# A change to a kernel

A Trainium2 kernel in Tile for eight cores. Each change is traced through the code before it is run; then its result is given, and at the end why.

## The inputs

From the reference program:

~~~python
kernel_name = 'mk_cond_resid_d2_seqx_r8_57bb48'
~~~

The reference program's inputs, by name, type and shape, before any split over the cores:

~~~text
x: bfloat16 [128, 32, 128]
cond_8: bfloat16 [128, 8]
L0_cond_W_base: bfloat16 [128, 128]
L0_cond_b_base: bfloat16 [128]
L0_cond_As: bfloat16 [8, 16, 128]
L0_cond_Bs: bfloat16 [8, 128, 16]
L1_cond_skill_gate: bfloat16 [8, 128, 512]
L1_cond_skill_up: bfloat16 [8, 128, 512]
L1_cond_skill_down: bfloat16 [8, 512, 128]
L1_cond_shared_gate: bfloat16 [128, 512]
L1_cond_shared_up: bfloat16 [128, 512]
L1_cond_shared_down: bfloat16 [512, 128]
~~~

## The kernel

This version passes the check below.

~~~python
import ml_dtypes
import numpy as np
import concourse.bass as bass
import concourse.tile as tile
from concourse import mybir
from concourse.dve_ops import TENSOR_TENSOR_REDUCE
from concourse.masks import make_identity
BF = mybir.dt.bfloat16
F32 = mybir.dt.float32
I32 = mybir.dt.int32
U32 = mybir.dt.uint32
U16 = mybir.dt.uint16
ACT = mybir.ActivationFunctionType
ALU = mybir.AluOpType
AX = mybir.AxisListType
ET = mybir.EngineType
R8 = ("core_a", "core_b", "hbm")
NS = 129
def input_shard_spec():
    return {"x": (R8, None, None), "cond_8": (R8, None)}
def _table():
    t = np.zeros((16, 193), np.float32)
    t[:, 177:193] = np.eye(16)
    for s in range(16):
        t[s, 0:128] = 8.0 * ((np.arange(128) % 16) == s)
        t[s, 128:144] = s < np.arange(16)
        t[s, 128 + s] = -100.0
        t[s, 144] = 2.0 * s
    t[:, 145:153] = np.arange(8)
    t[:, 153:161] = 16 * np.arange(8) + 100
    t[:, 161:177] = np.arange(16) - 100
    return t.astype(ml_dtypes.bfloat16)
def kernel(tc: tile.TileContext, ins: dict, outs: list) -> None:
    nc = tc.nc
    out = outs[0]
    x, cond = ins["x"], ins["cond_8"]
    table = nc.inline_tensor(_table(), name="route_table")
    with (
        tc.sbuf_pool(name="const", bufs=1) as cp,
        tc.sbuf_pool(name="wts", bufs=1) as wp,
        tc.sbuf_pool(name="act", bufs=1) as ap,
        tc.sbuf_pool(name="work", bufs=3) as kp,
        tc.psum_pool(name="pg", bufs=3) as pg,
        tc.psum_pool(name="pu", bufs=2) as pu,
        tc.psum_pool(name="py", bufs=1) as py,
        tc.manual_schedule(),
    ):
        xtok = ap.tile([128, 4, 128], BF, name="xtok")
        nc.sync.dma_start(out=xtok[:].rearrange("p j f -> p (j f)"),
                          in_=x[:, :, :].rearrange("s t f -> (s t f)").rearrange("(p f) -> p f", p=128))
        as_ = cp.tile([128, 128], BF, name="as_")
        nc.sync.dma_start(out=as_[:], in_=ins["L0_cond_As"][:, :, :].rearrange("e r c -> (e r) c"))
        cond16 = cp.tile([16, 8], BF, name="cond16")
        nc.scalar.dma_start(out=cond16[:], in_=cond[:, :])
        bs = cp.tile([128, 8, 16], BF, name="bs")
        nc.scalar.dma_start(out=bs[:], in_=ins["L0_cond_Bs"][:, :, :].rearrange("e o r -> o e r"))
        nc.scalar.preload_act_table(ACT.Gelu_apprx_tanh)
        ct = cp.tile([16, 193], BF, name="ct")
        nc.gpsimd.dma_start(out=ct[:], in_=table[:, :])
        ident = cp.tile([128, 128], BF, name="ident")
        make_identity(nc, ident[:])
        wb = cp.tile([128, 128], BF, name="wb")
        nc.gpsimd.dma_start(out=wb[:], in_=ins["L0_cond_W_base"][:, :])
        bb = cp.tile([128, 1], BF, name="bb")
        nc.gpsimd.dma_start(out=bb[:], in_=ins["L0_cond_b_base"][:].rearrange("(p o) -> p o", o=1))
        sg = wp.tile([128, 512], BF, name="sg")
        su = wp.tile([128, 512], BF, name="su")
        sd = wp.tile([128, 4, 128], BF, name="sd")
        WG = [wp.tile([128, 2, 512], BF, name=f"wg{j}") for j in range(4)]
        WU = [wp.tile([128, 2, 512], BF, name=f"wu{j}") for j in range(4)]
        WD = [wp.tile([128, 2, 4, 128], BF, name=f"wd{j}") for j in range(4)]
        def ldg(t, n, j):
            nc.sync.dma_start(out=t[j][:], in_=ins[n][2 * j:2 * j + 2].rearrange("e h i -> h e i"))
        def ldd(j):
            nc.sync.dma_start(out=WD[j][:].rearrange("p e c h -> p e (c h)"),
                              in_=ins["L1_cond_skill_down"][2 * j:2 * j + 2].rearrange("e (p c) h -> p e (c h)", c=4))
        nc.sync.dma_start(out=sg[:], in_=ins["L1_cond_shared_gate"][:, :])
        ldg(WG, "L1_cond_skill_gate", 0)
        nc.sync.dma_start(out=su[:], in_=ins["L1_cond_shared_up"][:, :])
        ldg(WU, "L1_cond_skill_up", 0)
        nc.sync.dma_start(out=sd[:], in_=ins["L1_cond_shared_down"][:, :].rearrange("(p c) h -> p c h", c=4))
        ldd(0)
        for j in range(1, 4):
            ldg(WG, "L1_cond_skill_gate", j)
            ldg(WU, "L1_cond_skill_up", j)
            ldd(j)
        zz = cp.tile([128, 512], BF, name="zz")
        nc.vector.memset(zz[:], 0.0)
        oneb = cp.tile([16, 128], BF, name="oneb")
        nc.vector.memset(oneb[:], 1.0)
        onef = cp.tile([16, 128], F32, name="onef")
        nc.vector.memset(onef[:], 1.0)
        xbuf = ap.tile([128, 512 + 512 + 1024 + 1024], BF, name="xbuf")
        nc.gpsimd.memset(xbuf[:, 0:512].bitcast(F32), 0.0)
        nc.gpsimd.memset(xbuf[:, 2048:3072].bitcast(F32), 0.0)
        x1T = xbuf[:, 512:1024]
        xw = xbuf[:, 1024:2048].rearrange("p (k f) -> p k f", k=2)
        YP, YR, YE = 776 * 2, NS * 16, 520 * 2
        yall = ap.tile([128, YP + 2 * YR + YE], BF, name="yall")
        nc.vector.memset(yall[:, 0:YP].bitcast(F32), 0.0)
        nc.vector.memset(yall[:, YP + 2 * YR:].bitcast(F32), 0.0)
        nc.gpsimd.memset(yall[:, YP:YP + 2 * YR].bitcast(F32), 0.0)
        ybuf = [yall[:, YP + YR * h:YP + YR * h + YR] for h in range(2)]
        wm = py.tile([128, 512], F32, name="wm", tag="y")
        def warm(n, w=512):
            for i in range(n):
                nc.tensor.matmul(wm[:, 0:w], lhsT=zz[:, 0:128], rhs=zz[:, 0:w], start=True, stop=True)
        warm(4)
        warm(1, 256)
        regs = {}
        for en, vs in ((nc.tensor, (1, 2, 4, 8, 32)), (nc.scalar, (1, 2, 4, 256)), (nc.vector, (1, 4, 256))):
            regs[en.engine] = {v: en.to_reg(v) for v in vs}
        cf = cp.tile([16, 8], F32, name="cf")
        nc.vector.tensor_copy(cf[:], cond16[:])
        crep = cp.tile([16, 8, 16], BF, name="crep")
        nc.vector.tensor_copy(crep[:], cond16[:].unsqueeze(2).to_broadcast([16, 8, 16]))
        m8 = cp.tile([16, 8], F32, name="m8")
        nc.vector.max(out=m8[:], in_=cf[:])
        ix = cp.tile([16, 8], U32, name="ix")
        nc.vector.max_index(out=ix[:], in_max=m8[:], in_values=cf[:])
        dd = cp.tile([16, 2], F32, name="dd")
        nc.vector.tensor_sub(dd[:, 0:1], m8[:, 0:1], m8[:, 1:2])
        nc.vector.tensor_sub(dd[:, 1:2], m8[:, 1:2], m8[:, 0:1])
        ixf = cp.tile([16, 2], F32, name="ixf")
        nc.vector.tensor_copy(ixf[:], ix[:, 0:2])
        tp = pg.tile([128, 4, 128], BF, name="tp", tag="g")
        for j in range(4):
            nc.tensor.transpose(tp[:, j, :], xtok[:, j, :], ident[:])
        pr = pg.tile([128, 512], F32, name="pr", tag="g")
        nc.tensor.matmul(pr[:, 16:32], lhsT=crep[:].rearrange("s e r -> s (e r)"), rhs=ident[0:16, 0:16], start=True, stop=True)
        tq = pg.tile([128, 3, 128], BF, name="tq", tag="g")
        l0w = cp.tile([128, 3, 128], BF, name="l0w")
        nc.tensor.transpose(tq[:, 0, :], as_[:], ident[:])
        xT = ap.tile([128, 128, 4], BF, name="xT")
        nc.vector.tensor_copy(xT[:, 0:64, :].rearrange("p t j -> p j t"), tp[:, :, 0:64])
        nc.scalar.copy(xT[:, 64:128, :].rearrange("p t j -> p j t"), tp[:, :, 64:128])
        nc.vector.tensor_copy(l0w[:, 0, :], tq[:, 0, :])
        xTh = [xT[:, 64 * i:64 * i + 64, :].rearrange("p t j -> p (t j)") for i in range(2)]
        mk = cp.tile([16, 2, 8], BF, name="mk")
        nc.vector.tensor_tensor(out=mk[:], in0=ct[:, 145:153].unsqueeze(1).to_broadcast([16, 2, 8]),
                                in1=ixf[:].unsqueeze(2).to_broadcast([16, 2, 8]), op=ALU.is_equal)
        w2 = cp.tile([128, 16], F32, name="w2")
        nc.vector.tensor_scalar_mul(w2[:], pr[:, 16:32], 2.0)
        mm = cp.tile([16, 8], BF, name="mm")
        nc.vector.tensor_add(mm[:], mk[:, 0, :], mk[:, 1, :])
        ph = [pu.tile([128, 2, 512], F32, name=f"ph{i}", tag="u") for i in range(2)]
        warm(1, 256)
        nc.tensor.transpose(tq[:, 1, :], bs[:].rearrange("o e r -> o (e r)"), ident[:])
        nc.scalar.copy(l0w[:, 1, :], tq[:, 1, :])
        for i in range(2):
            nc.tensor.matmul(ph[i][:, 0, 0:256], lhsT=l0w[:, 0, :], rhs=xTh[i], start=True, stop=True)
        nc.tensor.matmul(pr[0:16, 0:8], lhsT=ct[:, 128:144], rhs=mm[:], start=True, stop=True)
        nc.tensor.matmul(pr[:, 8:16], lhsT=oneb[:], rhs=mm[:], start=True, stop=True)
        nc.tensor.transpose(tq[:, 2, :], wb[:], ident[:])
        nc.scalar.copy(l0w[:, 2, :], tq[:, 2, :])
        th = cp.tile([16, 2], F32, name="th")
        nc.scalar.activation(out=th[:], in_=dd[:], func=ACT.Tanh, scale=0.5)
        bbf = cp.tile([128, 1], F32, name="bbf")
        nc.scalar.copy(bbf[:], bb[:])
        hts = ap.tile([128, 16, 32], BF, name="hts")
        for i in range(2):
            nc.vector.tensor_tensor(out=hts[:, 8 * i:8 * i + 8, :], in0=ph[i][:, 0, 0:256].rearrange("p (s t) -> p s t", t=32),
                                    in1=w2[:, 8 * i:8 * i + 8].unsqueeze(2).to_broadcast([128, 8, 32]), op=ALU.mult)
        oo = cp.tile([16, 8, 16], BF, name="oo")
        nc.vector.tensor_tensor(out=oo[:], in0=pr[0:16, 0:8].unsqueeze(2).to_broadcast([16, 8, 16]),
                                in1=ct[:, 161:177].unsqueeze(1).to_broadcast([16, 8, 16]), op=ALU.is_equal)
        kv = cp.tile([16, 8, 2], BF, name="kv")
        s2f = cp.tile([16, 1], F32, name="s2f")
        nc.vector.tensor_copy(s2f[:], ct[:, 144:145])
        nc.vector.tensor_copy(kv[:, :, 0], ct[:, 144:145].to_broadcast([16, 8]))
        nc.vector.tensor_scalar(out=kv[:, :, 1], in0=mk[:, 1, :], scalar1=32.0, scalar2=s2f[:], op0=ALU.mult, op1=ALU.add)
        cnt = cp.tile([1, 24], I32, name="cnt")
        nc.vector.tensor_scalar(out=cnt[:, 0:8], in0=pr[0:1, 8:16], scalar1=1.0, scalar2=None, op0=ALU.max)
        nc.vector.tensor_scalar(out=cnt[:, 8:16], in0=pr[0:1, 8:16], scalar1=1.0, scalar2=16.0, op0=ALU.max, op1=ALU.mult)
        nc.vector.tensor_scalar(out=cnt[:, 16:24], in0=pr[0:1, 8:16], scalar1=1.0, scalar2=64.0, op0=ALU.max, op1=ALU.mult)
        wk = cp.tile([16, 2], F32, name="wk")
        nc.vector.tensor_scalar(out=wk[:], in0=th[:], scalar1=0.5, scalar2=0.5, op0=ALU.mult, op1=ALU.add)
        wd_ = cp.tile([16, 2, 16], F32, name="wd_")
        nc.vector.tensor_tensor(out=wd_[:], in0=ct[:, 177:193].unsqueeze(1).to_broadcast([16, 2, 16]),
                                in1=wk[:].unsqueeze(2).to_broadcast([16, 2, 16]), op=ALU.mult)
        for i in range(2):
            o = ph[i][:, 1, 0:256]
            nc.tensor.matmul(o, lhsT=ident[:], rhs=xTh[i], start=True, stop=False)
            nc.tensor.matmul(o, lhsT=l0w[:, 2, :], rhs=xTh[i], start=False, stop=False)
            nc.tensor.matmul(o, lhsT=l0w[:, 1, :], rhs=hts[:, 8 * i:8 * i + 8, :].rearrange("p s t -> p (s t)"), start=False, stop=True)
            nc.scalar.activation(out=x1T[:, 256 * i:256 * i + 256], in_=o, func=ACT.Identity, bias=bbf[:], scale=1.0)
        pi = py.tile([128, 512], F32, name="pi", tag="y")
        for e in range(8):
            nc.tensor.matmul(pi[0:16, 16 + 2 * e:18 + 2 * e], lhsT=oo[:, e, :], rhs=kv[:, e, :], start=True, stop=True)
        xl = cp.tile([16, 2, 8], BF, name="xl")
        nc.vector.tensor_copy(xl[:].rearrange("r k e -> r e k"), pi[0:16, 16:32].rearrange("r (e k) -> r e k", k=2))
        nc.tensor.matmul(pi[:, 0:16], lhsT=ct[:, 0:128], rhs=xl[:].rearrange("r k e -> r (k e)"), start=True, stop=True)
        nc.tensor.matmul(pi[:, 32:64], lhsT=onef[:], rhs=wd_[:].rearrange("s k t -> s (k t)"), start=True, stop=True)
        xi = cp.tile([128, 2, 8], U16, name="xi")
        nc.vector.tensor_copy(xi[:].rearrange("p k e -> p (k e)"), pi[:, 0:16])
        wkb = cp.tile([128, 2, 16], F32, name="wkb")
        nc.vector.tensor_copy(wkb[:].rearrange("p k s -> p (k s)"), pi[:, 32:64])
        for k in range(2):
            nc.vector.tensor_tensor(out=xw[:, k, :].rearrange("p (s t) -> p s t", t=32), in0=x1T.rearrange("p (s t) -> p s t", t=32),
                                    in1=wkb[:, k, :].unsqueeze(2).to_broadcast([128, 16, 32]), op=ALU.mult)
        xs = ap.tile([128, 2, 8, 16, 32], BF, name="xs")
        def xgather(j, v):
            src = x1T if v == 0 else xbuf[:, 1024:2048]
            nc.gpsimd.indirect_copy(xs[:, v, 2 * j:2 * j + 2].rearrange("p e s t -> p (e s t)").bitcast(F32).rearrange("p (n t) -> p n t", t=16),
                                    src.bitcast(F32).rearrange("p (s t) -> p s t", t=16), xi[:, v, 2 * j:2 * j + 2], i_know_this_is_slow=True)
        for j in range(4):
            xgather(j, 0)
            xgather(j, 1)
        sr = cp.tile([16, 8], F32, name="sr")
        nc.vector.tensor_add(sr[:], pr[0:16, 0:8], ct[:, 153:161])
        pd = cp.tile([16, 2, 8], F32, name="pd")
        nc.vector.tensor_tensor(out=pd[:], in0=mk[:], in1=sr[:].unsqueeze(1).to_broadcast([16, 2, 8]), op=ALU.mult)
        sid = cp.tile([16, 2], BF, name="sid")
        with nc.allow_low_precision(reason="slot ids are integers below 128: exact in bf16"):
            nc.vector.tensor_reduce(out=sid[:], in_=pd[:], axis=AX.X, op=ALU.add)
        ciA = cp.tile([128, 2], U16, name="ciA")
        ciB = cp.tile([128, 2], U16, name="ciB")
        def combine_lists():
            nc.tensor.matmul(pi[:, 64:66], lhsT=ct[:, 0:128], rhs=sid[:], start=True, stop=True)
            nc.vector.tensor_scalar(out=ciA[:], in0=pi[:, 64:66], scalar1=768.0, scalar2=None, op0=ALU.min)
            nc.vector.tensor_scalar(out=ciB[:], in0=pi[:, 64:66], scalar1=-760.0, scalar2=0.0, op0=ALU.add, op1=ALU.max)
        def loads(eng_type, lo, hi):
            _, vals = nc.values_load_multi_w_load_instructions(
                cnt[0:1, lo:hi], engines=[eng_type], min_val=1, max_val=1024,
                skip_runtime_bounds_check_because="counts are clamped to 1..16 where they are computed")
            return vals
        pe_r, pe_o, ac_i, ac_o, ac_y, dv_i, dv_o = [], [], [], [], [], [], []
        def pe_shapes():
            r = regs[ET.PE]
            pc = loads(ET.PE, 0, 16)
            for e in range(0, 8, 2):
                sr_ = [nc.tensor.shape_register(2 * e + i) for i in range(4)]
                one = (r[1], r[1])
                nc.tensor.move_shape(sr_, [sh for d in range(2) for sh in (
                    [(r[1], r[2]), (r[4], r[8]), (r[32], pc[e + d]), one], [(r[1], pc[8 + e + d]), one, one, one])])
                pe_r.extend([sr_[0], sr_[2]])
                pe_o.extend([sr_[1], sr_[3]])
        def act_shapes():
            r = regs[ET.Activation]
            acv = loads(ET.Activation, 8, 16)
            for e in range(8):
                sr_ = [nc.scalar.shape_register(3 * e + i) for i in range(3)]
                one = (r[1], r[1])
                nc.scalar.move_shape(sr_, [[(r[1], acv[e]), (r[256], r[2]), one, one], [(r[4], acv[e]), (r[1], r[2]), one, one], [(r[1], acv[e]), one, one, one]])
                ac_i.append(sr_[0])
                ac_o.append(sr_[1])
                ac_y.append(sr_[2])
        def dve_shapes():
            r = regs[ET.DVE]
            dvv = loads(ET.DVE, 8, 24)
            for e in range(0, 8, 2):
                rg = [nc.vector.shape_register(2 * e + i) for i in range(4)]
                one = (r[1], r[1])
                nc.vector.move_shape(rg, [sh for d in range(2) for sh in (
                    [(r[256], r[4]), (r[1], dvv[e + d]), one, one], [(r[1], dvv[8 + e + d]), one, one, one])])
                dv_i.extend([rg[0], rg[2]])
                dv_o.extend([rg[1], rg[3]])
        hs = ap.tile([128, 4, 512], BF, name="hs")
        act_shapes()
        dve_shapes()
        x1v = x1T.rearrange("p (t h j) -> p h j t", h=2, j=2)
        hsv = hs[:].rearrange("p c (t h j) -> p c h j t", h=2, j=2)
        fin = {}
        def base_mm(h):
            fin[h] = pg.tile([128, 2, 128], F32, name=f"fin{h}", tag="g")
            for j in range(2):
                nc.tensor.matmul(fin[h][:, j, :], lhsT=x1v[:, h, j], rhs=ident[:], start=(j == 0), stop=False, skip_group_check=True)
                for c in range(4):
                    nc.tensor.matmul(fin[h][:, j, :], lhsT=hsv[:, c, h, j], rhs=sd[:, c, :], start=False, stop=False, skip_group_check=True)
        units = [("s", 0), ("s", 1)] + [(e, h) for e in range(8) for h in range(2)]
        G, U, GE, HH, Y = {}, {}, {}, {}, {}
        def rhs(i, v):
            e, h = units[i]
            return xs[:, v, e].rearrange("p s (q h j) -> p h s q j", h=2, j=2)[:, h].shape_from_register(pe_r[e])
        def mm_g(i, cc):
            e, h = units[i]
            G[i, cc] = pg.tile([128, 2, 256], F32, name="g_e", tag="g")
            if e == "s":
                nc.tensor.matmul(G[i, cc][:].rearrange("p k f -> p (k f)"), lhsT=sg[:, bass.ds(2 * h + cc, 128, step=4)], rhs=x1T, start=True, stop=True)
                return
            for k in range(2):
                nc.tensor.matmul(G[i, cc][:, k, :].shape_from_register(pe_o[e]), lhsT=WG[e // 2][:, e % 2, bass.ds(2 * cc + k, 128, step=4)],
                                 rhs=rhs(i, 0), start=True, stop=True)
        def mm_u(i):
            e, h = units[i]
            U[i] = pu.tile([128, 4, 256], F32, name="u_e", tag="u")
            if e == "s":
                for k in range(2):
                    nc.tensor.matmul(U[i][:, 2 * k:2 * k + 2, :].rearrange("p k f -> p (k f)"), lhsT=su[:, bass.ds(2 * h + k, 128, step=4)], rhs=x1T, start=True, stop=True)
                return
            for c in range(4):
                nc.tensor.matmul(U[i][:, c, :].shape_from_register(pe_o[e]), lhsT=WU[e // 2][:, e % 2, bass.ds(c, 128, step=4)],
                                 rhs=rhs(i, 1), start=True, stop=True)
        def gelu(i, cc):
            e, h = units[i]
            if cc == 0:
                GE[i] = kp.tile([128, 256, 4], BF, name="ge_e", tag="ge")
            if e == "s":
                nc.scalar.activation(out=GE[i][:].rearrange("p f c -> p (f c)")[:, 512 * cc:512 * cc + 512],
                                     in_=G[i, cc][:].rearrange("p k f -> p (k f)"), func=ACT.Gelu_apprx_tanh)
                return
            nc.scalar.activation(out=GE[i][:, :, 2 * cc:2 * cc + 2].rearrange("p f k -> p k f").shape_from_register(ac_o[e]),
                                 in_=G[i, cc][:].shape_from_register(ac_i[e]), func=ACT.Gelu_apprx_tanh)
        def mul(i):
            e, h = units[i]
            if e == "s":
                nc.vector.tensor_tensor(out=hs[:, 2 * h:2 * h + 2, :].rearrange("p c f -> p (c f)"), in0=GE[i][:].rearrange("p f c -> p (f c)"),
                                        in1=U[i][:].rearrange("p c f -> p (c f)"), op=ALU.mult)
                return
            HH[i] = kp.tile([128, 4, 256], BF, name="hh", tag="hh")
            nc.vector.custom_op(TENSOR_TENSOR_REDUCE, out=HH[i][:].rearrange("p c f -> p f c").shape_from_register(dv_i[e]),
                                in0=U[i][:].rearrange("p c f -> p f c").shape_from_register(dv_i[e]),
                                in1=GE[i][:].rearrange("p f c -> p (f c)").shape_from_register(dv_o[e]), s0=0.0, s1=1.0)
        def mm_d(i):
            e, h = units[i]
            if e == "s":
                return
            for c in range(4):
                nc.tensor.matmul(yps[:, h, :].shape_from_register(pe_o[e]), lhsT=WD[e // 2][:, e % 2, c, :],
                                 rhs=HH[i][:, c, :].shape_from_register(pe_o[e]), start=(c == 0), stop=(c == 3))
        def yev(i):
            e, h = units[i]
            if e == "s":
                return
            o = 16 * (16 * e + (1 if e >= 6 else 0))
            nc.scalar.activation(out=ybuf[h][:, o:o + 256].shape_from_register(ac_y[e]), in_=yps[:, h, :].shape_from_register(ac_y[e]), func=ACT.Identity)
        yg = [ap.tile([128, 2, 32, 16], BF, name=f"yg{h}") for h in range(2)]
        def ygather(h, b):
            sl = ybuf[h][:, 1536 * b:1552 + 512 * b]
            nc.gpsimd.indirect_copy(yg[h][:, b].rearrange("p n t -> p (n t)").bitcast(F32).rearrange("p (n t) -> p n t", t=8),
                                    sl.bitcast(F32).rearrange("p (s t) -> p s t", t=8), (ciB if b else ciA)[:], i_know_this_is_slow=True)
        def combine(h, b):
            v = yg[h][:, b].rearrange("p (k s) (q j) -> p k j (s q)", k=2, j=2)
            for j in range(2):
                for k in range(2):
                    nc.tensor.matmul(fin[h][:, j, :], lhsT=v[:, k, j], rhs=ident[:], start=False, stop=(b == 1 and k == 1), skip_group_check=True)
        n = len(units)
        mm_g(0, 0)
        mm_g(0, 1)
        mm_u(0)
        mm_g(1, 0)
        mm_u(1)
        mm_g(1, 1)
        combine_lists()
        pe_shapes()
        yps = py.tile([128, 2, 256], F32, name="yps", tag="y")
        mm_g(2, 0)
        for i in range(n):
            for cc in range(2):
                gelu(i, cc)
            if i >= 2:
                yev(i - 2)
            mul(i)
            if i + 2 < n:
                mm_g(i + 2, 1)
            mm_d(i)
            if i + 2 < n:
                mm_u(i + 2)
            if i + 3 < n:
                mm_g(i + 3, 0)
            if units[i] == (6, 1):
                ygather(0, 0)
                ygather(1, 0)
                base_mm(0)
            if units[i] == (7, 0):
                base_mm(1)
                combine(0, 0)
                combine(1, 0)
        yev(n - 2)
        yev(n - 1)
        osb = ap.tile([128, 2, 256], BF, name="osb")
        every = [ap.tile([128, 8, 256], BF, name=f"every{h}") for h in range(2)]
        for h in range(2):
            ygather(h, 1)
            combine(h, 1)
            nc.vector.tensor_copy(osb[:, h, 0:128], fin[h][:, 0, :])
            nc.scalar.copy(osb[:, h, 128:256], fin[h][:, 1, :])
        with tc.collective(replica_groups=[list(range(8))], shared_outs=[every[0][:], every[1][:]], sems=2) as cc:
            for h in range(2):
                cc.remote_dma_broadcast_einops(every[h][:], osb[:, h, :], remote_sem=cc.sems[h], repeat="R p f -> S p R f")
            for h in range(2):
                cc.wait_inc(cc.sems[h], 16, acquire=[every[h][:]])
        ov = out[:, :, :].rearrange("b t f -> (b t f)").rearrange("(r p h f) -> h p r f", r=8, p=128, h=2)
        for h in range(2):
            nc.sync.dma_start(out=ov[h], in_=every[h][:])
~~~

## The check

Each version is built for the chip and then run in the instruction-level simulator with its race detector on. The run must end, and the outputs must be finite and agree with the reference within bounds. A version can fail by a data race, a semaphore race, a deadlock, NaN or inf, wrong values, a read of memory that it has not written, or a refusal by the build. The simulator fills memory that was never written with NaN and refuses most reads of bytes that still belong to an earlier tile. Tile gives a tile its slot at its first write; tiles of one tag take their slots in the order in which the code first writes them, while other ready work may be reordered; a deadlock over slots is found when the kernel is built. The race detector takes semaphore waits and drains, with what follows from them, as order. Queue order serves between TensorE's matmuls and transposes, except in the row-tile case below; on another engine it does not order a compute instruction's write after an earlier compute instruction's read, whatever the distance. It also counts as data races, when nothing orders them, two engines on one PSUM bank and 32-partition quadrant, reads included; two matmuls from different row tiles of one tiling mode into one bank and quadrant; and two Pool instructions in which different Q7 cores both read or both write the same 16 partitions, the cores being counted from each operand's start partition. A wait on an engine's compute instruction covers its earlier compute instructions. Most reads of SBUF or PSUM bytes last written under another tensor's name are refused, padding included.

## Change 1, to the kernel above

~~~diff
--- before.py
+++ after.py
@@ -40,9 +40,8 @@
         tc.sbuf_pool(name="wts", bufs=1) as wp,
         tc.sbuf_pool(name="act", bufs=1) as ap,
         tc.sbuf_pool(name="work", bufs=3) as kp,
-        tc.psum_pool(name="pg", bufs=3) as pg,
+        tc.psum_pool(name="pg", bufs=4) as pg,
         tc.psum_pool(name="pu", bufs=2) as pu,
-        tc.psum_pool(name="py", bufs=1) as py,
         tc.manual_schedule(),
     ):
         xtok = ap.tile([128, 4, 128], BF, name="xtok")
@@ -95,13 +94,15 @@
         nc.gpsimd.memset(xbuf[:, 2048:3072].bitcast(F32), 0.0)
         x1T = xbuf[:, 512:1024]
         xw = xbuf[:, 1024:2048].rearrange("p (k f) -> p k f", k=2)
-        YP, YR, YE = 776 * 2, NS * 16, 520 * 2
-        yall = ap.tile([128, YP + 2 * YR + YE], BF, name="yall")
-        nc.vector.memset(yall[:, 0:YP].bitcast(F32), 0.0)
-        nc.vector.memset(yall[:, YP + 2 * YR:].bitcast(F32), 0.0)
-        nc.gpsimd.memset(yall[:, YP:YP + 2 * YR].bitcast(F32), 0.0)
-        ybuf = [yall[:, YP + YR * h:YP + YR * h + YR] for h in range(2)]
-        wm = py.tile([128, 512], F32, name="wm", tag="y")
+        ypad0 = ap.tile([128, 776 * 2], BF, name="ypad0")
+        yA = [ap.tile([128, 97 * 16], BF, name=f"yA{h}") for h in range(2)]
+        yB = [ap.tile([128, 33 * 16], BF, name=f"yB{h}") for h in range(2)]
+        ypad1 = ap.tile([128, 776 * 2], BF, name="ypad1")
+        nc.vector.memset(ypad0[:].bitcast(F32), 0.0)
+        for t in yB + yA:
+            nc.gpsimd.memset(t[:].bitcast(F32), 0.0)
+        nc.gpsimd.memset(ypad1[:].bitcast(F32), 0.0)
+        wm = pu.tile([128, 1024], F32, name="wm", tag="u")
         def warm(n, w=512):
             for i in range(n):
                 nc.tensor.matmul(wm[:, 0:w], lhsT=zz[:, 0:128], rhs=zz[:, 0:w], start=True, stop=True)
@@ -144,14 +145,19 @@
         mm = cp.tile([16, 8], BF, name="mm")
         nc.vector.tensor_add(mm[:], mk[:, 0, :], mk[:, 1, :])
         ph = [pu.tile([128, 2, 512], F32, name=f"ph{i}", tag="u") for i in range(2)]
-        warm(1, 256)
+        def fill(n):
+            for i in range(n):
+                nc.tensor.matmul(ph[0][:, 1, 256:512], lhsT=zz[:, 0:128], rhs=zz[:, 0:256], start=True, stop=True)
+        fill(3)
         nc.tensor.transpose(tq[:, 1, :], bs[:].rearrange("o e r -> o (e r)"), ident[:])
         nc.scalar.copy(l0w[:, 1, :], tq[:, 1, :])
         for i in range(2):
             nc.tensor.matmul(ph[i][:, 0, 0:256], lhsT=l0w[:, 0, :], rhs=xTh[i], start=True, stop=True)
         nc.tensor.matmul(pr[0:16, 0:8], lhsT=ct[:, 128:144], rhs=mm[:], start=True, stop=True)
         nc.tensor.matmul(pr[:, 8:16], lhsT=oneb[:], rhs=mm[:], start=True, stop=True)
+        fill(1)
         nc.tensor.transpose(tq[:, 2, :], wb[:], ident[:])
+        fill(2)
         nc.scalar.copy(l0w[:, 2, :], tq[:, 2, :])
         th = cp.tile([16, 2], F32, name="th")
         nc.scalar.activation(out=th[:], in_=dd[:], func=ACT.Tanh, scale=0.5)
@@ -184,7 +190,7 @@
             nc.tensor.matmul(o, lhsT=l0w[:, 2, :], rhs=xTh[i], start=False, stop=False)
             nc.tensor.matmul(o, lhsT=l0w[:, 1, :], rhs=hts[:, 8 * i:8 * i + 8, :].rearrange("p s t -> p (s t)"), start=False, stop=True)
             nc.scalar.activation(out=x1T[:, 256 * i:256 * i + 256], in_=o, func=ACT.Identity, bias=bbf[:], scale=1.0)
-        pi = py.tile([128, 512], F32, name="pi", tag="y")
+        pi = pg.tile([128, 256], F32, name="pi", tag="g")
         for e in range(8):
             nc.tensor.matmul(pi[0:16, 16 + 2 * e:18 + 2 * e], lhsT=oo[:, e, :], rhs=kv[:, e, :], start=True, stop=True)
         xl = cp.tile([16, 2, 8], BF, name="xl")
@@ -198,10 +204,10 @@
         for k in range(2):
             nc.vector.tensor_tensor(out=xw[:, k, :].rearrange("p (s t) -> p s t", t=32), in0=x1T.rearrange("p (s t) -> p s t", t=32),
                                     in1=wkb[:, k, :].unsqueeze(2).to_broadcast([128, 16, 32]), op=ALU.mult)
-        xs = ap.tile([128, 2, 8, 16, 32], BF, name="xs")
+        xs = [[ap.tile([128, 2, 16, 32], BF, name=f"xs{v}{j}") for j in range(4)] for v in range(2)]
         def xgather(j, v):
             src = x1T if v == 0 else xbuf[:, 1024:2048]
-            nc.gpsimd.indirect_copy(xs[:, v, 2 * j:2 * j + 2].rearrange("p e s t -> p (e s t)").bitcast(F32).rearrange("p (n t) -> p n t", t=16),
+            nc.gpsimd.indirect_copy(xs[v][j][:].rearrange("p e s t -> p (e s t)").bitcast(F32).rearrange("p (n t) -> p n t", t=16),
                                     src.bitcast(F32).rearrange("p (s t) -> p s t", t=16), xi[:, v, 2 * j:2 * j + 2], i_know_this_is_slow=True)
         for j in range(4):
             xgather(j, 0)
@@ -271,7 +277,7 @@
         G, U, GE, HH, Y = {}, {}, {}, {}, {}
         def rhs(i, v):
             e, h = units[i]
-            return xs[:, v, e].rearrange("p s (q h j) -> p h s q j", h=2, j=2)[:, h].shape_from_register(pe_r[e])
+            return xs[v][e // 2][:, e % 2].rearrange("p s (q h j) -> p h s q j", h=2, j=2)[:, h].shape_from_register(pe_r[e])
         def mm_g(i, cc):
             e, h = units[i]
             G[i, cc] = pg.tile([128, 2, 256], F32, name="g_e", tag="g")
@@ -315,18 +321,19 @@
             e, h = units[i]
             if e == "s":
                 return
+            Y[i] = pg.tile([128, 256], F32, name="yps", tag="g")
             for c in range(4):
-                nc.tensor.matmul(yps[:, h, :].shape_from_register(pe_o[e]), lhsT=WD[e // 2][:, e % 2, c, :],
+                nc.tensor.matmul(Y[i][:].shape_from_register(pe_o[e]), lhsT=WD[e // 2][:, e % 2, c, :],
                                  rhs=HH[i][:, c, :].shape_from_register(pe_o[e]), start=(c == 0), stop=(c == 3))
         def yev(i):
             e, h = units[i]
             if e == "s":
                 return
-            o = 16 * (16 * e + (1 if e >= 6 else 0))
-            nc.scalar.activation(out=ybuf[h][:, o:o + 256].shape_from_register(ac_y[e]), in_=yps[:, h, :].shape_from_register(ac_y[e]), func=ACT.Identity)
+            dst = yA[h][:, 256 * e:256 * e + 256] if e < 6 else yB[h][:, 16 + 256 * (e - 6):272 + 256 * (e - 6)]
+            nc.scalar.activation(out=dst.shape_from_register(ac_y[e]), in_=Y[i][:].shape_from_register(ac_y[e]), func=ACT.Identity)
         yg = [ap.tile([128, 2, 32, 16], BF, name=f"yg{h}") for h in range(2)]
         def ygather(h, b):
-            sl = ybuf[h][:, 1536 * b:1552 + 512 * b]
+            sl = (yB if b else yA)[h][:]
             nc.gpsimd.indirect_copy(yg[h][:, b].rearrange("p n t -> p (n t)").bitcast(F32).rearrange("p (n t) -> p n t", t=8),
                                     sl.bitcast(F32).rearrange("p (s t) -> p s t", t=8), (ciB if b else ciA)[:], i_know_this_is_slow=True)
         def combine(h, b):
@@ -343,7 +350,6 @@
         mm_g(1, 1)
         combine_lists()
         pe_shapes()
-        yps = py.tile([128, 2, 256], F32, name="yps", tag="y")
         mm_g(2, 0)
         for i in range(n):
             for cc in range(2):
~~~

### Trace

1. The diff, hunk by hunk.
   - Pools: `pg` goes from 3 to 4 bufs, and `py` (1 buf) is gone.
   - `yall` and its `ybuf` views become separate tiles `ypad0`, `yA0`, `yA1`, `yB0`, `yB1` and `ypad1`, with new memsets. `wm` moves to `pu`, tag `u`.
   - `warm(1, 256)` becomes `fill(3)`, and `fill(1)` and `fill(2)` are added. They write `ph[0][:, 1, 256:512]`.
   - `pi` moves to `pg`, tag `g`, at 256 columns.
   - `xs` becomes eight tiles, with `xgather` and `rhs` re-indexed.
   - `yps` becomes a `Y[i]` tile per unit in tag `g`. `yev` and `ygather` use `yA` and `yB`. The old `yps` line is removed.

2. PSUM space. A `u` slot is 4 x 256 x 4 = 4096 bytes, two banks, and two of them make four banks. A `g` slot is at most 2048 bytes, one bank, and four make four banks. The sum is eight, which is what the Trainium skill's PSUM page gives per partition. `wm` at 1024 F32 is exactly 4096 bytes. It fits.

3. `wm` and `ph`. The `u` order is `wm`, `ph0`, `ph1`, `U0`. `wm` has only TensorE writes and none after the two early `warm` calls, so `ph1` can take its slot. `fill(3)` makes `ph0`'s first write. Could a `fill` break the sum in `ph[0][:, 1, 0:256]`, which shares its bank? The skill says `first_mm` clears the bits of the whole bank. The last `fill(2)` stands before that group's `start=True`, both on TensorE, so no group is open at that point. The DVE reads for `hts` touch `ph[0][:, 0]`, another bank. Columns 256:512 are never read. `zz` is memset before `warm`. Closed.

4. `pi` in tag `g`. The first writes are `tp`, `pr`, `tq`, `pi`, filling four slots, then `G00`, `G01`, `G10`, `G11`. The first three take the slots of `tp`, `pr` and `tq`; the last reads of those are the `xT` copies, `sr` and the `l0w` copies. `pi` stays live until `combine_lists()`, which is written after `mm_g(1, 1)`. Does `G11` then wait for `pi` in a cycle? It can take `G00`'s slot after `gelu(0, 0)`, an ACT instruction that needs only `G00`. `combine_lists` then frees `pi`. The eight small groups in `pi` each finish in one matmul on their own columns, so cleared bits lose nothing. Closed.

5. Steady state in `g`. The order is `G40`, `G41`, `Y2`, `G50`, `G51`, `Y3`, `G60`, `G61`, `Y4`, `G70`.
   - `Y2` meets `G30`, `G31`, `G40`, `G41` and needs `gelu(3, 0)`. `G50` needs `gelu(3, 1)`.
   - `G51` meets `G40`, `G41`, `Y2`, `G50` and needs `gelu(4, 0)`. `Y3` needs `gelu(4, 1)`.
   - `G60` meets `Y2`, `G50`, `G51`, `Y3` and needs `yev(2)`, next on ACT after `gelu(4, 1)`. Its matmuls are already issued.
   - `G61` and `Y4` need the two halves of `gelu(5)`; `G70` needs `yev(3)`.
   In each case the releasing ACT instruction needs only earlier work. `mm_u(5)` needs `mul(3)`, which needs `gelu(3)` and `U3`; both come earlier.

6. The tail, n = 18, with (6,1) at i = 15. The order is `G171`, `Y15`, `fin0`, `Y16`, `fin1`, `Y17`.
   - `G171` waits for `gelu(16, 0)`, `Y15` for `gelu(16, 1)`, and `fin0` for `yev(14)`.
   - `Y16` waits for `gelu(17, 0)`, whose input `G170` is older.
   - `fin1` waits for `gelu(17, 1)`, and `Y17` for `yev(15)`.
   - `yev(16)` and `yev(17)` follow their own matmuls.
   There is no cycle, even with `fin0` and `fin1` held to the end.

7. `Y[i]` contents. The matmuls write 16 x count columns through `pe_o[e]`, and `yev` reads the same count through `ac_y[e]`. Both come from `cnt[0:1, 8:16]`. `start=(c == 0)` opens the group in a bank of its own. Nothing unwritten is read here.

8. `xs` split. The old `xs[:, v, 2 * j:2 * j + 2]` is now `xs[v][j]`, and expert e reads `xs[v][e // 2][:, e % 2]`. The sizes match, and the gather writes each tile fully. Closed.

9. `yA` and `yB` addressing. `ciA` is min(8 x slot, 768), so its largest index starts slot 96, the last 8 F32 of the 776 in `yA`; that slot stays zero. `ciB` is max(8 x slot - 760, 0), so slot 96 gives 8, the second group of `yB`, which matches `16 + 256 * (e - 6)`. Slot 127 gives 256, and 256 + 8 = 264 F32, the end of `yB`. The selected values are right. ACT writes `yA` up to e = 5, and `yev(13)` precedes `ygather(0, 0)` in code.

10. What were the old pads for? The selected indices never leave the slice, so a purely selective gather would need none. The sizes tell more.
    - `YP` is 776 F32, exactly the length of the A slice, placed in front of `ybuf[0]`.
    - The A slice of `ybuf[1]` ends at 1552 bf16. One further slice length reaches 3104, while the region ends at 2064. The remainder is 1040 bf16, or 520 F32, and `YE` is `520 * 2`.
    - `xbuf` agrees: `x1T` is 512 long with 512 zeros before it, and `xw` is 1024 long with 1024 zeros after it.
    These constants fit a gather whose access reaches one source length to each side of its slice. The Trainium skill does not say how far this instruction reads.

11. Under that reach, who owns the neighbouring bytes? Before the change every byte of the window belonged to `yall`, or to `xbuf` for the first gathers. After it, `ygather(0, 0)` reads from `yA0`. Whether the layout follows `tile()` order or the memset order `yB + yA`, the bytes in front are `ypad0` or `yB`, and those behind are `yA1`. They are finite because the memsets cover them, so NaN is not the symptom. But they were last written under other names, and the check refuses such a read, "padding included". `ypad0` and `ypad1` are never read by any printed line under their own names, so they serve only as such neighbours. `xbuf` was not split, so the x gathers keep one name.

12. Could the same reach be a race instead? In the old code the window of `ybuf[1]`'s A slice covered the e >= 6 area that ACT was still writing, and that version passed. The detector therefore does not appear to count the extra window, and the ownership check is the likelier one to object.

13. Weighing. The PSUM slots, the fills, the indices and the `xs` split all close. One fault remains: the first y gather reaching bytes of differently named tiles. It would be met on every schedule if the reach is real. The evidence for it is the exact fit of the pad constants, not a stated rule, so doubt remains. The forecast is a refused read at `ygather(0, 0)`; if the window is not checked, the version passes.

Verdict before the run: it reads memory that it has not written, or goes out of bounds (chance of passing: 40 in 100).

### Result

The version passed the check.

## Why change 1 passed

A near version was refused by the build:

~~~text
ValueError: Not enough space for pool "py" with 4 kb per partition, max_allocated=0 in MemoryType.PSUM. There was 1 banks left
Pool allocated at kernel.py:55
~~~

From that version to this one:

~~~diff
--- before.py
+++ after.py
@@ -41,7 +41,6 @@
         tc.sbuf_pool(name="act", bufs=1) as ap,
         tc.sbuf_pool(name="work", bufs=3) as kp,
-        tc.psum_pool(name="pg", bufs=3) as pg,
+        tc.psum_pool(name="pg", bufs=4) as pg,
         tc.psum_pool(name="pu", bufs=2) as pu,
-        tc.psum_pool(name="py", bufs=2) as py,
         tc.manual_schedule(),
     ):
@@ -192,5 +191,5 @@
             nc.tensor.matmul(o, lhsT=l0w[:, 1, :], rhs=hts[:, 8 * i:8 * i + 8, :].rearrange("p s t -> p (s t)"), start=False, stop=True)
             nc.scalar.activation(out=x1T[:, 256 * i:256 * i + 256], in_=o, func=ACT.Identity, bias=bbf[:], scale=1.0)
-        pi = py.tile([128, 256], F32, name="pi", tag="y")
+        pi = pg.tile([128, 256], F32, name="pi", tag="g")
         for e in range(8):
             nc.tensor.matmul(pi[0:16, 16 + 2 * e:18 + 2 * e], lhsT=oo[:, e, :], rhs=kv[:, e, :], start=True, stop=True)
@@ -323,5 +322,5 @@
             if e == "s":
                 return
-            Y[i] = py.tile([128, 256], F32, name="yps", tag="y")
+            Y[i] = pg.tile([128, 256], F32, name="yps", tag="g")
             for c in range(4):
                 nc.tensor.matmul(Y[i][:].shape_from_register(pe_o[e]), lhsT=WD[e // 2][:, e % 2, c, :],
~~~

The change fits because PSUM is exactly full. A `u` slot is 4 x 256 F32, 4096 bytes, two banks. A `g` slot is one bank. `bufs=4` for `pg` and `bufs=2` for `pu` make 4 + 4 = 8 banks, the eight per partition that the Trainium skill's PSUM page states. The deciding line is `Y[i] = pg.tile([128, 256], F32, name="yps", tag="g")`, with `pi` in the same tag, so no third pool is needed.

The near version kept `py` with `bufs=2` beside `pg` at 3 and `pu` at 2: 3 + 4 + 2 = 9 banks. Each 1 KiB `yps` or `pi` tile is padded to a bank, so `py` asked for two banks, the message's 4 kb, with "1 banks left".

Sharing tag `g` could have produced a slot cycle instead. It does not: the early ones wait for ACT or DVE reads of `tp`, `pr`, `tq` or `pi`, the others for a `gelu` or `yev`, and in each case the matmuls whose result is read are already issued. For example, `G60` waits for `yev(2)`, which follows `gelu(4, 1)` on ACT.

The split y buffers hold because `ciA` stops at 768 and `ciB` at 256, and eight F32 from there end the 776 of `yA` and the 264 of `yB`.

The trace in hindsight. Steps 10 to 13 went wrong in the reach they inferred, not in their sums of the pad sizes. Step 10 said "These constants fit a gather whose access reaches one source length to each side of its slice", and step 11 built a refused read on that. The reach was inferred from pad sizes; no printed line or skill page states it. Step 9 had already shown each selected index inside its own tile. The pass shows that the check refused no such read; whether the instruction touches neighbouring bytes on a chip stays open (not run).

Step 12 held evidence against the reach, the pass of the earlier version, but turned it into an inference about the race detector that was also unsupported. Step 11 said the memsets cover the bytes around `yA0` under an order of tiles in memory that nothing printed fixes.

Step 4's line "`combine_lists` then frees `pi`" holds only with its DVE reads into `ciA` and `ciB`. Step 2's eight banks, and steps 5 and 6 on the slots, stand.

To carry over. When PSUM tiles move between pools, add the slots in whole banks and then follow the shared tag in first-write order to the last read or write that frees each slot. A read beyond the selected indices needs a stated rule, not pad sizes that happen to fit.
